# A change to a kernel

A Trainium2 kernel in raw Bass. Each change is traced through the code before it is run; then its result is given, and at the end why.

## The inputs

From the reference program:

~~~python
kernel_name = 'mk_adaln_d1_jaxref_r4_60af2d'
~~~

The reference program's inputs, by name, type and shape:

~~~text
L0_attn_x: float32 [4, 2048, 256]
L0_attn_Wq: float32 [256, 256]
L0_attn_Wk: float32 [256, 256]
L0_attn_Wv: float32 [256, 256]
L0_attn_Wo: float32 [256, 256]
L0_attn_bo: float32 [256]
L0_attn_proj: float32 [16, 64, 16]
L0_ffn_router_prob: float32 [4, 512, 4]
L0_ffn_norm_w: float32 [256]
L0_ffn_norm_b: float32 [256]
L0_ffn_q_w: float32 [256, 256]
L0_ffn_q_b: float32 [256]
L0_ffn_k_w: float32 [256, 256]
L0_ffn_k_b: float32 [256]
L0_ffn_v_w: float32 [256, 256]
L0_ffn_v_b: float32 [256]
L0_ffn_o_w: float32 [256, 256]
L0_ffn_o_b: float32 [256]
L0_c: float32 [4, 256]
L0_wmod: float32 [256, 1536]
~~~

## The kernel

This version passes the check below. Parts that the changes do not touch are left out, as marked.

~~~python
from contextlib import ExitStack
import concourse.bass as bass
from concourse import mybir
F32 = mybir.dt.float32
F32R = mybir.dt.float32r
ALU = mybir.AluOpType
ACT = mybir.ActivationFunctionType
AX = mybir.AxisListType
P = 128
CH = 512
TPC = CH // P
PARTS = ((0, 0), (0, 1), (1, 0))
HP = P // 2
# ... lines 14 to 16 left out
class Chain:
    def __init__(self, eng, sem):
        self.eng, self.sem, self.base, self.n, self.outer = eng, sem, 0, 0, []
    def __call__(self, ins):
        ins.then_inc(self.sem, 1)
        self.n += 1
        self.eng.wait_ge(self.sem, self.base + self.n)
    def enter(self, i, per):
        self.outer.append((self.base, self.n, per))
        self.base, self.n = self.base + self.n + i * per, 0
    def leave(self, trips):
        assert self.n == self.outer[-1][2], self.n
        self.base, n, per = self.outer.pop()
        self.n = n + per * trips
def adaln_block(nc, x, Wq, Wk, Wv, Wo, bo, proj, norm_w, norm_b, q_w, q_b, k_w, k_b, v_w, v_b, o_w, o_b,
                cond, wmod, out):
    B, T, D = x.shape
    NH, NM, DK = proj.shape
    H2N, EXPERTS = 8, 4
    DH = D // H2N
    KD = D // P
    NT, NC = T // P, T // CH
    GR = NH * NM // P
    assert NC == EXPERTS and NT == NC * TPC and KD == 2 and GR == 8
# ... lines 41 to 43 left out
    width = [D >> e for e in range(EXPERTS)]
    expert = (3, 1, 0, 2)
    slot_of = {e: s for s, e in enumerate(expert)}
    results = (3, 2, 1, 0)
    stages = [[(0, 3)]]
    stages += [[(h, c), (h + 1, c)] for h, c in ((0, 1), (0, 2), (2, 1), (0, 0), (2, 0), (4, 0), (6, 0))]
    units = [unit for stage in stages for unit in stage]
    assert sorted(units) == [(h, c) for h in range(H2N) for c in range(NC) if h * DH < width[c]]
    first_of = [units.index(stage[0]) for stage in stages]
# ... lines 53 to 55 left out
    MAXU = TPC * NC
    SLOTS = len(stages) * STEPS
# ... lines 58 to 62 left out
    LOOK, EARLY = 24, 4
    INSIDE = (NC - 1) * EARLY
    stream = [(0, i, kc) for kc in expert for i in range(TPC)]
    stream += [(u, i, kc) for u in range(1, NU) for i in range(TPC) for kc in range(NC)]
    last_of = {u: p for p, (u, _, _) in enumerate(stream)}
    RECIPROCALS = ((3, 54), (2, 56), (1, 58), (0, 60))
    OUT_SLOTS = {3: 58, 2: 60, 1: 62}
    PER_P = 17
    LAG = 4
    SETUP_BANK = (0, 1, 7, 2, 6, 7, 0, 1)
    PIECES = (1, 2, 3, 4, 5, 6, 7, 10, 12, 14, 16, 18)
    k_scr = nc.dram_tensor("k_scr", (2, D, T), F32, kind="Internal").ap()
    q_scr = nc.dram_tensor("q_scr", (2, D, T), F32, kind="Internal").ap()
    mod_scr = nc.dram_tensor("mod_scr", (B, 4 * D), F32, kind="Internal").ap()
    one_scr = nc.dram_tensor("one_scr", (KS6, T), F32, kind="Internal").ap()
    with ExitStack() as ctx:
        def sb(name, shape, dt=F32, stack=ctx):
            return stack.enter_context(nc.sbuf_tensor(name, shape, dt))
        def sem(name):
            return ctx.enter_context(nc.semaphore(name))
        X = sb("X", [P, NT, D])
        W1T = sb("W1T", [P, 2, KD, 2 * D], F32R)
        WvT = sb("WvT", [P, KD, D])
        WoT = sb("WoT", [P, KD, D])
        WoG, BOG = sb("WoG", [P, KD, D]), sb("BOG", [P, D])
        W2T = sb("W2T", [P, KD, 3 * D])
        OWT = sb("OWT", [P, KD, D])
        OWG = sb("OWG", [P, KD, D])
        PB = sb("PB", [P, 2, 2, CH], F32R)
        MODB = sb("MODB", [P, B, 4, D])
        MODC = sb("MODC", [P, 2, KD, B])
        BO, OBE = sb("BO", [P, D]), sb("OBE", [P, sum(width)])
        COLS = sb("COLS", [P, 5, KD])
        COLM = sb("COLM", [P, 2, 2])
        QBS = sb("QBS", [P, KD])
        ident = sb("ident", [P, P])
        ones = sb("ones", [P, DH])
        minus_half = sb("minus_half", [P, NT])
        STAT = sb("STAT", [P, NT, 6])
        MV = sb("MV", [P, NT, 2])
        VE = sb("VE", [P, NT])
        RSTD = sb("RSTD", [P, NT])
        NEGM, NMR = sb("NEGM", [P, NT]), sb("NMR", [P, NT])
        NW, DW = sb("NW", [P, GR, 32]), sb("DW", [P, GR, 32])
        s0 = ExitStack()
        WN = sb("WN", [P, 8, KD, D], stack=s0)
        PN = sb("PN", [P, GR, P], stack=s0)
        WM = sb("WM", [P, KD, 6 * D], stack=s0)
        CT = sb("CT", [P, KD, B], stack=s0)
        CE = sb("CE", [P, KD, B], stack=s0)
        SC = sb("SC", [P, KD, B], stack=s0)
        GS = sb("GS", [B, 2, 2, D], stack=s0)
        MR = sb("MR", [B, 4, D], stack=s0)
        OB, VBC = sb("OB", [P, D], stack=s0), sb("VBC", [P, KD, P], stack=s0)
        s0.close()
        s1 = ExitStack()
        QOP = sb("QOP", [97, QS6, CH], F32R, stack=s1)
        KOP = sb("KOP", [97, KS6, T], F32R, stack=s1)
        CS = sb("CS", [2 * DH, 2, CH], stack=s1)
        s1.close()
        PHIQ = sb("PHIQ", [P, GR, T])
        s2 = ExitStack()
        XH = sb("XH", [P, 2, D], stack=s2)
        HT = sb("HT", [P, KD, P], stack=s2)
        HTR = sb("HTR", [P, 2, KD, P], F32R, stack=s2)
        QK = sb("QK", [P, 2 * D], stack=s2)
        SQ = sb("SQ", [P, 2 * D], stack=s2)
        N2 = sb("N2", [P, 2, 2 * NH], stack=s2)
        QKT = sb("QKT", [P, 2, 4, P], F32R, stack=s2)
        MXK, MXQ = sb("MXK", [P, NH], stack=s2), sb("MXQ", [P, NH], stack=s2)
        XSK = sb("XSK", [P, NH * NM], stack=s2)
        PK = sb("PK", [P, 2, NH * NM], stack=s2)
        V1 = sb("V1", [P, 2, D], stack=s2)
        STAT1, MV1 = sb("STAT1", [P, 2, 6], stack=s2), sb("MV1", [P, 2, 2], stack=s2)
        VE1, RSTD1 = sb("VE1", [P, 2], stack=s2), sb("RSTD1", [P, 2], stack=s2)
# ... lines 138 to 143 stand in the diff
        TS1 = sb("TS1", [P, 2, 2, CH], stack=s5)
        s5.close()
        X2 = sb("X2", [P, TPC, D])
        XNT = sb("XNT", [P, KD, CH])
        QKS = sb("QKS", [P, 3, 2, CH], F32R)
        XSQ = sb("XSQ", [P, 2, NH * NM])
        MT = sb("MT", [P, 2, CH])
        MXP = sb("MXP", [P, 2, TPC, NC])
        MXN = sb("MXN", [P, 2, 32])
        MXT = sb("MXT", [P, 2, 32])
        s3 = ExitStack()
        NUM = sb("NUM", [P, NC + 1, CH], stack=s3)
        s3.close()
        DENS = sb("DENS", [P, CH])
        KVS = DENS[:].rearrange("p (a j n) -> p a j n", a=2, j=2)
        NUMS = sb("NUMS", [P, 2, CH])
        R = sb("R", [P, TPC, 2, 4, 2])
        RB = sb("RB", [P, TPC, 2, P])
        SUM = sb("SUM", [P, NC + 1, CH])
        PS = ctx.enter_context(nc.psum_tensor("PS", [P, 8, CH], F32))
        def bank(i, n=1):
            return PS[:, i:i + n, :].rearrange("p b n -> p (b n)")
        def out_ps(e):
            if e == 0:
                return bank(2, 2)
            return bank(0) if e == 1 else bank(1)[:, (0 if e == 2 else 4 * width[2]):][:, 0:TPC * width[e]]
        names = """wqk_in wv_in wr_in ct_in wma_in wmb_in modc mr_ok mod_st mod_in vec_in pj_in id0 id_ok nb0 mh_ok mk0
                   wT wT_sb pT pT_sb sig sc_ok mod mod_rows setup_ok
                   x_first x_rest ve1 rstd1 xh xT hT hT_hi hT_lo qk qkv qk_sb sq v_sb n2 qkT qkT_sb qkT_lo xwk xwq xk_sb xq_sb expk expq
                   phik kv n2_half kv_sb eqt kvT phiq gated xb kw_ok
                   den den_sb num num_sb denT rec rb rT mt yps x1
                   ve2 rs3 rstd2 ve3 nmr3 h2 x2 x2T xn_sb qp q_hi q_lo scr0 scr1 scr2 vp v2_sb vb_ok obm
                   q_in0 q_in1 q_in2 q_in3 q_in4 q_in5 kf0 kf1 kf2 kf3 k_in1 k_in2 k_in3 k_in4 k_in5 k_in6 k_in7
                   one_set one_st k_one am am_rd top top_ps top_sb mxt shift0 shift1 shift2 shift3 shift4 shift5
                   sc_b ex pv psum_t den2 cs_up c_out pool_own rcp at at_last base ops fin st0 st1 st2 st3 fin_n dve_own""".split()
        S = {n: sem(n) for n in names}
        q_in = [S[f"q_in{i}"] for i in range(QS6)]
        shift = [S[f"shift{i}"] for i in range(QS6)]
        block = ctx.enter_context(nc.Block())
        xv = x.rearrange("b (c t p) d -> p (b c) t d", p=P, t=TPC)
        ov = out.rearrange("b (c t p) d -> p (b c) t d", p=P, t=TPC)
        scr = [S[f"scr{i}"] for i in range(3)]
        st = [S[f"st{i}"] for i in range(NC)]
        def slot(s):
            return slice(s * TPC, (s + 1) * TPC)
        def blocks(s):
            n0 = 3 * s + (1 if s > slot_of[0] else 0)
            return [(n0 + t, t) for t in ((0, 1, 2, 3) if expert[s] == 0 else (0, 1, 2))]
        def max_bank(p):
            return p % 3
        def kinds(s):
            qk = [("q", s, n) for n, _ in blocks(s)]
            return [("x", s, h) for h in range(2)] + qk[:2] + [("v", s, 0)] + qk[2:] + [("v", s, 1)]
        def depth(s):
            return KD if expert[s] == 0 else 1
        order = [kind for s in range(NC) for kind in kinds(s)]
        place = {kind: i for i, kind in enumerate(order)}
        def ring(kind):
            return 5 + place[kind] % 3
        def freed(b, kind):
            if place[kind] < 3:
                return S["kw_ok"], 6 * (b + 1)
            what, s, i = order[place[kind] - 3]
            if what == "q":
                return S["q_lo"], NQ * b + i + 1
            if what == "v":
                return S["v2_sb"], 2 * (NC * b + s) + i + 1
            return S["xn_sb"], xns(b, s) + depth(s) * (i + 1)
        def xns(b, s):
            return 2 * ((NC + 1) * b + s + (1 if s > slot_of[0] else 0))
        def exps(b, p, n, w, q):
            return 2 * ((NU * b + first_of[p]) * STEPS + n * len(stages[p]) + w) + q + 1
        def score_bank(p, n, w, q):
            return 3 + (exps(0, p, n, w, q) - 1) % 3
        def sums(k):
            return (TS0, TS1)[k % PSUMS // 2][:, k % 2]
        def acc_rows(p):
            return DH * len(stages[p])
# ... lines 222 to 231 left out
        def wait_all(eng, *waits):
            for s_, value in waits:
                eng.wait_ge(s_, value)
        @block.sync
        def _(sp):
# ... lines 237 to 253 left out
            for n, src in enumerate((norm_w, norm_b, q_b, k_b, v_b)):
                sp.dma_start(COLS[:, n], src.rearrange("(k p) -> p k", p=P),
                             allow_slow_non_contiguous=True).then_inc(S["vec_in"], 16)
            for dst, src in ((OB, o_b), (BO, bo)):
                sp.dma_start(dst[:], src.rearrange("(a n) -> a n", a=1).broadcast_to([P, D])).then_inc(S["vec_in"], 16)
# ... lines 259 to 263 left out
            sp.dma_start(MODB[:].rearrange("p b m d -> p (b m d)"),
                         mod_scr.rearrange("(a b) n -> a (b n)", a=1).broadcast_to([P, B * 4 * D])).then_inc(S["mod_in"], 16)
            sp.wait_ge(S["one_set"], 1)
            for i in range(KS6):
                sp.dma_start(one_scr[i:i + 1, :].rearrange("o (p n) -> (o p) n", n=DH), ones[0:T // DH, :]
                             ).then_inc(S["one_st"], 16)
            sp.wait_ge(S["one_st"], 16 * KS6)
            def load_q(b, u):
                h, c = units[u]
                for r, half in ((0, 0), (32, 1), (64, 0)):
                    sp.dma_start(QOP[r:r + DH, u % QS6].bitcast(F32),
                                 q_scr[half, h * DH:(h + 1) * DH, c * CH:(c + 1) * CH]).then_inc(q_in[u % QS6], 16)
            def batch(b, last):
                for s in range(NC):
                    e = expert[s]
                    for n, t in blocks(s):
                        dst, j = (k_scr, t) if t < 2 else (q_scr, t - 2)
                        sp.wait_ge(S["q_lo"], NQ * b + n + 1)
                        if s > 0 and t == 0:
                            sp.wait_ge(S["num"], 2 * NC * (b + 1))
                            for r, half in ((0, 0), (32, 0), (64, 1)):
                                sp.dma_start(KOP[r:r + DH, 0, e * CH:(e + 1) * CH].bitcast(F32),
                                             QKS[0:DH, n % 3, half].bitcast(F32)).then_inc(S[f"kf{e}"], 16)
                        for half in range(2):
                            sp.dma_start(dst[half, j * P:(j + 1) * P, e * CH:(e + 1) * CH],
# ... lines 289 to 291 left out
                    if s == 0:
                        sp.wait_ge(S["num"], 2 * NC * (b + 1))
                        for r, half in ((0, 0), (32, 0), (64, 1)):
                            sp.dma_start(KOP[r:r + DH, 0, e * CH:(e + 1) * CH].bitcast(F32),
                                         k_scr[half, 0:DH, e * CH:(e + 1) * CH]).then_inc(S[f"kf{e}"], 16)
# ... lines 297 to 301 left out
                def load_k(h):
                    for r, half in ((0, 0), (32, 0), (64, 1)):
                        sp.dma_start(KOP[r:r + DH, h % KS6].bitcast(F32),
                                     k_scr[half, h * DH:(h + 1) * DH, :]).then_inc(S[f"k_in{h}"], 16)
                def load_shift(u):
                    sp.wait_ge(S["mxt"], (NU - 1) * b + u)
                    for g in range(4):
                        dst = QOP[96:97, u % QS6, :].bitcast(F32).rearrange("o (t g n) -> o t g n", t=TPC, g=4)[:, :, g]
                        sp.dma_start(dst, MXT[32 * g:32 * g + TPC, u % 2, :]).then_inc(shift[u % QS6], 16)
# ... lines 311 to 314 left out
                for p, stage in enumerate(stages):
# ... lines 316 to 318 left out
                    if p < len(stages) - 1:
# ... lines 320 to 326 left out
                for k, e in enumerate(results):
# ... lines 328 to 342 left out
        def _(pool):
# ... lines 344 to 347 left out
            g.affine_select(out=ident[:], in_=ident[:], compare_op=ALU.not_equal, fill=1.0, base=0,
# ... lines 349 to 370 left out
            def norms(b, t, par):
                wait_all(pool, (S["sq"], b * NT + t + 1))
                sq = SQ[:].rearrange("p (h d) -> p h d", d=DK)
                for i, w in enumerate((8, 4, 2)):
# ... lines 375 to 390 left out
            def gated_output(b):
# ... lines 392 to 394 left out
                g.tensor_tensor(WoG[:], WoT[:], gate.broadcast_to([P, KD, D]), ALU.mult).then_inc(S["gated"], 1)
                g.tensor_tensor(BOG[:], BO[:], gate.rearrange("p o d -> p (o d)"), ALU.mult).then_inc(S["gated"], 1)
            def with_bias(b, t):
                wait_all(pool, (S["gated"], 2 * (b + 1)))
                g.tensor_tensor(X[:, t], X[:, t], BOG[:], ALU.add).then_inc(S["xb"], 1)
            def batch(b):
                def tile(t, par, at):
                    n = b * NT + t
                    if at >= 2:
                        wait_all(pool, (S["kv"], n - 1))
                    wait_all(pool, (S["expk"], n + 1))
                    g.tensor_scalar(PK[:, par], XSK[:], FAVOR_EPS, PHI, ALU.add, ALU.mult).then_inc(S["phik"], 1)
                    if at < NT - 1:
                        norms(b, t + 1, 1 - par)
                    if at < NT - 2:
                        low_h(b, t + 2)
                    if at == LAG:
                        gated_output(b)
                    if at >= LAG:
                        with_bias(b, t - LAG)
                    if at < NT - 3:
                        rsqrt_tile(b, t + 3, 1 - par)
                        first_norm(b, t + 3, 1 - par, at + 3)
                over_tiles(tile)
                for t in range(NT - LAG, NT):
                    with_bias(b, t)
                def halves(s, h):
                    return slice(s * TPC + 2 * h, s * TPC + 2 * h + 2)
                def deviations(s, h):
                    cols, n = halves(s, h), 2 * (NC * b + s) + h + 1
                    wait_all(pool, (S["ve2"], n))
                    g.tensor_tensor(RSTD[:, cols], VE[:, cols], minus_half[:, cols], ALU.pow).then_inc(S["rstd2"], 1)
                def deviations_again(s, h):
                    cols, n = halves(s, h), 2 * (NC * b + s) + h + 1
                    wait_all(pool, (S["ve3"], 2 * n))
                    g.tensor_tensor(RSTD[:, cols], VE[:, cols], minus_half[:, cols], ALU.pow).then_inc(S["rs3"], 1)
                    wait_all(pool, (S["rs3"], n))
                    g.tensor_tensor(NMR[:, cols], NEGM[:, cols], RSTD[:, cols], ALU.mult).then_inc(S["nmr3"], 1)
                for s in range(NC):
                    deviations(s, 0)
                    deviations(s, 1)
                    deviations_again(s, 0)
                    deviations_again(s, 1)
                own_g = Chain(pool, S["pool_own"])
                own_g.enter(b, PER_P)
                gate = MODB[:, bass.ds(b, 1), 3, :]
                own_g(g.tensor_tensor(OWG[:], OWT[:], gate.broadcast_to([P, KD, D]), ALU.mult))
                def output_base(e, step, t0, t1):
                    m = width[e]
                    some = slice(slot_of[e] * TPC + t0, slot_of[e] * TPC + t1)
                    if step == 0:
                        own_g(g.tensor_tensor(Hh[:, some, 0:m], Hh[:, some, 0:m], OBE[:, sum(width[:e]):sum(width[:e + 1])]
                                              .rearrange("p (o d) -> p o d", o=1).broadcast_to([P, t1 - t0, m]), ALU.add))
                    elif step == 1:
                        own_g(g.tensor_tensor(Hh[:, some], Hh[:, some], gate.broadcast_to([P, t1 - t0, D]), ALU.mult))
                    else:
                        g.tensor_tensor(X[:, some], X[:, some], Hh[:, some], ALU.add).then_inc(S["base"], 1)
                for e in results[:2]:
                    wait_all(pool, (S["x2"], NT * b + TPC * (slot_of[e] + 1)))
                    for h in range(2):
                        for step in range(3):
                            output_base(e, step, 2 * h, 2 * h + 2)
                pieces = [(e, step, 2 * h) for e in results[2:] for h in range(2) for step in range(3)]
                for k in range(SLOTS):
                    stage = stages[k // STEPS]
                    if k == 0:
                        pool.wait_ge(*stored(b, NQ - 2))
                    pool.wait_ge(S["ex"], exps(b, k // STEPS, k % STEPS, len(stage) - 1, 1))
                    if k >= PSUMS:
                        pool.wait_ge(S["den2"], SLOTS // 2 * b + (k - PSUMS) // 2 + 1)
                    pair = PR[:, k % 2, 0:len(stage)]
                    g.tensor_tensor(sums(k)[:, 0:len(stage)], pair[:, :, 0], pair[:, :, 1], ALU.add
                                    ).then_inc(S["psum_t"], 1)
                    if k in PIECES:
                        e, step, t0 = pieces[PIECES.index(k)]
                        output_base(e, step, t0, t0 + 2)
# ... lines 471 to 477 stand in the diff
            for b in range(B):
                prelude(b)
                batch(b)
        @block.scalar
        def _(act):
            a = nc.scalar
            act.wait_ge(S["nb0"], 1)
            for h0 in (0, 1, 2, 3, 8, 9, 10, 11):
                r, c = h0 % 2 * NM, (h0 // 8 * 4 + h0 % 4) * DK
                act.dma_start(PN[r:r + NM, h0 // 2:h0 // 2 + 3:2, c:c + DK],
                              proj[h0:h0 + 5:4].rearrange("b m d -> m b d")).then_inc(S["pj_in"], 16)
            act.wait_ge(S["ct_in"], 16 * KD)
            a.activation(CE[:], CT[:], ACT.Exp, scale=-1.0).then_inc(S["sig"], 1)
            act.wait_ge(S["modc"], 1)
            def modulated(b, t, at):
                n = b * NT + t
                waits = [(S["xT"], n + 1)]
                if at >= 1:
                    waits.append((S["qkv"], n))
                wait_all(act, *waits)
                for k in range(KD):
                    a.activation(HT[:, k], bank(5)[:, D + k * P:D + (k + 1) * P], ACT.Identity,
                                 bias=MODC[:, 0, k, bass.ds(b, 1)], scale=MODC[:, 1, k, bass.ds(b, 1)]
                                 ).then_inc(S["hT"], 1)
                    a.activation(HTR[:, 0, k], bank(5)[:, D + k * P:D + (k + 1) * P], ACT.Identity,
                                 bias=MODC[:, 0, k, bass.ds(b, 1)], scale=MODC[:, 1, k, bass.ds(b, 1)]
                                 ).then_inc(S["hT_hi"], 1)
            def project(b, t, at):
                n = b * NT + t
                act.wait_ge(S["qk"], n + 1)
                if at >= 1:
                    act.wait_ge(S["qkT"], n)
                a.activation(QK[:], bank(4), ACT.Copy).then_inc(S["qk_sb"], 1)
            def squares(b, t, at):
                n = b * NT + t
                if at >= 1:
                    act.wait_ge(S["n2"], n)
                act.wait_ge(S["qk_sb"], n + 1)
                a.activation(SQ[:], QK[:], ACT.Square).then_inc(S["sq"], 1)
            def transposed(b, t, at):
                n = b * NT + t
                act.wait_ge(S["qkT"], n + 1)
                if at >= 1:
                    act.wait_ge(S["xwq"], n)
                a.activation(QKT[:, 0].rearrange("p a n -> p (a n)"), bank(4), ACT.Copy).then_inc(S["qkT_sb"], 1)
            def values_out(b, t, par, at):
                n = b * NT + t
                act.wait_ge(S["qkv"], n + 1)
                if at >= 2:
                    act.wait_ge(S["kv"], n - 1)
                a.activation(V1[:, par], bank(5)[:, 0:D], ACT.Copy).then_inc(S["v_sb"], 1)
            def query_features(b, t, half, at_bank=6):
                if b + t + half == 0:
                    act.wait_ge(S["setup_ok"], 1)
                    act.wait_ge(S["mod_st"], 16)
                wait_all(act, (S["eqt"], 2 * (b * NT + t) + half + 1))
                a.activation(PHIQ[:, half * 4:half * 4 + 4, bass.ds(t * P, P)],
                             bank(at_bank).rearrange("p (g n) -> p g n", g=4), ACT.Copy, bias=FAVOR_EPS * PHI,
                             scale=PHI).then_inc(S["phiq"], 1)
            def prelude(b):
                modulated(b, 0, 0)
                project(b, 0, 0)
                squares(b, 0, 0)
                transposed(b, 0, 0)
                values_out(b, 0, 0, 0)
                modulated(b, 1, 1)
            def batch(b):
                def tile(t, par, at):
                    n = b * NT + t
                    if at < NT - 1:
                        project(b, t + 1, at + 1)
                    act.wait_ge(S["xk_sb"], n + 1)
                    a.activation(XSK[:], XSK[:], ACT.Exp).then_inc(S["expk"], 1)
                    if at < NT - 1:
                        squares(b, t + 1, at + 1)
# ... lines 553 to 576 left out
                def spread(s, h):
# ... lines 578 to 583 left out
                    a.activation(RB[:, two].rearrange("p i j (g d) -> p (i j g) d", d=DK),
                                 src.broadcast_to([P, 4 * 2 * 4, DK]), ACT.Copy).then_inc(S["rb"], 1)
                def centred(s, h):
# ... lines 587 to 590 left out
                    for i in (2 * h, 2 * h + 1):
                        t = s * TPC + i
                        a.activation(X2[:, i, 0:m], Hh[:, t, 0:m], ACT.Identity, bias=NMR[:, t:t + 1],
# ... lines 594 to 605 left out
                def second_values(s, h):
                    act.wait_ge(S["vp"], 2 * (NC * b + s) + h + 1)
                    t = expert[s] * TPC + 2 * h
# ... lines 609 to 645 left out
                def upper_rows(p):
                    rows = acc_rows(p)
                    act.wait_ge(S["pv"], SLOTS * b + STEPS * (p + 1))
                    if p >= 1:
                        act.wait_ge(S["fin_n"], len(stages) * b + p)
                    a.activation(CS[0:rows, 0], PS[2 * DH:2 * DH + rows, 6, :], ACT.Copy).then_inc(S["cs_up"], 1)
                    act.wait_ge(S["den2"], SLOTS // 2 * b + STEPS // 2 * (p + 1))
                    if p >= 1:
                        act.wait_ge(S["c_out"], len(stages) * b + p)
                    a.activation(CS[0:rows, 1], PS[2 * DH:2 * DH + rows, 7, :], ACT.Copy).then_inc(S["cs_up"], 1)
                act.wait_ge(S["top_ps"], b + 1)
                a.activation(QOP[96:97, 0, :], PS[96:97, 7, :], ACT.Copy).then_inc(S["top_sb"], 1)
                for k in range(SLOTS):
# ... lines 659 to 664 left out
                    for w in range(len(stages[p])):
# ... lines 666 to 671 left out
                upper_rows(len(stages) - 1)
# ... lines 673 to 675 left out
        def finish(dve, v, b, p, j):
            h, c = stages[p][0]
            z = NC if h >= 4 else c
            r, rows = h % 4 * DH, acc_rows(p)
            dve.wait_ge(S["cs_up"], 2 * (len(stages) * b + p) + j + 1)
            dst = (NUM, SUM)[j]
            v.tensor_tensor(dst[r:r + rows, z], PS[0:rows, 6 + j, :], CS[0:rows, j], ALU.add
                            ).then_inc(S[("fin_n", "c_out")[j]], 1)
        @block.vector
        def _(dve):
            v = nc.vector
            own = Chain(dve, S["dve_own"])
            dve.wait_ge(S["sig"], 1)
            own(v.tensor_scalar_add(CE[:], CE[:], 1.0))
            own(v.reciprocal(SC[:], CE[:]))
            v.tensor_tensor(SC[:], SC[:], CT[:], ALU.mult).then_inc(S["sc_ok"], 1)
            def scores_weight(w):
                dve.wait_ge(S["wT"], w + 1)
                src = bank(w).rearrange("p (k n) -> p k n", k=KD)
                for k in range(KD):
# ... lines 696 to 698 left out
                    for j in range(2):
                        own(v.tensor_scalar(hi[:, j], sk[:, j], QS, None, ALU.mult))
# ... lines 701 to 704 left out
                        else:
                            own(low)
# ... lines 707 to 712 left out
            def first_set_up():
                scores_weight(0)
                scores_weight(1)
                for j in range(2):
                    dve.wait_ge(S["pT"], j + 1)
                    own(v.tensor_copy(PB[:, 0, j], bank(2 + j)))
                    own(v.tensor_tensor(PB[:, 1, j], bank(2 + j), PB[:, 0, j].bitcast(F32), ALU.subtract))
                dve.wait_ge(S["mod"], 1)
                fm = bank(6)[:, 0:2 * KD * B].rearrange("p (m k b) -> p m k b", m=2, k=KD)
                own(v.tensor_copy(MODC[:, 0], fm[:, 0]))
                v.tensor_scalar(MODC[:, 1], fm[:, 1], 1.0, None, ALU.add).then_inc(S["modc"], 1)
                weight(2)
            def second_set_up():
                dve.wait_ge(S["vec_in"], 16 * 7)
                for k in range(KD):
                    v.tensor_copy(VBC[:, k], COLS[:, 4, k:k + 1].broadcast_to([P, P])).then_inc(S["vb_ok"], 1)
                dve.wait_ge(S["mod_rows"], 1)
                own(v.tensor_copy(MR[:].rearrange("b m d -> b (m d)"), PS[0:B, 0:2].rearrange("b q n -> b (q n)")))
                own(v.tensor_scalar(MR[:, 2], MR[:, 2], 1.0, None, ALU.add))
                gate, t0, t1 = MR[:, 0:4:3], GS[:, 0], GS[:, 1]
                own(v.tensor_scalar(t0, gate, 0.0, 2.0, ALU.is_ge, ALU.mult))
                own(v.tensor_scalar(t0, t0, -1.0, None, ALU.add))
                own(v.scalar_tensor_tensor(t1, gate, -1.0, gate, ALU.mult, ALU.max))
# ... lines 736 to 738 left out
            def third_set_up():
# ... lines 740 to 742 left out
                for e in (2, 3):
                    own(v.tensor_copy(COLM[0:width[e], e - 2], COLS[0:width[e], 0:2, 0]))
                own(v.tensor_scalar(QBS[:], COLS[:, 2], SCALE, None, ALU.mult))
                own(v.memset(NW[:], 0.0))
                own(v.memset(DW[:], 0.0))
                dve.wait_ge(S["obm"], 1)
                for e in range(EXPERTS):
                    o, m = sum(width[:e]), width[e]
                    own(v.tensor_tensor(OBE[:, o:o + m], bank(3)[:, o:o + m], OB[:, 0:m], ALU.add))
# ... lines 752 to 754 left out
            def statistics(tiles, srcs, signal, negated=False):
                for t, src in zip(tiles, srcs):
                    v.bn_stats(STAT[:, t], src).then_inc(S["dve_own"], 1)
                    own.n += 1
                wait_all(dve, (S["dve_own"], own.base + own.n))
                for t in tiles:
                    v.bn_aggr(MV[:, t], STAT[:, t]).then_inc(S["dve_own"], 1)
                    own.n += 1
                dve.wait_ge(S["dve_own"], own.base + own.n)
# ... lines 764 to 767 left out
            def mark(ins):
                ins.then_inc(S["dve_own"], 1)
                own.n += 1
                return own.base + own.n
# ... lines 772 to 799 left out
            def shifted(src, mx, dst, counted, signal):
                dve.wait_ge(S["dve_own"], counted)
                v.tensor_tensor(heads(dst), heads(src),
                                mx[:].rearrange("p (h o) -> p h o", o=1).broadcast_to([P, NH, NM]),
                                ALU.subtract).then_inc(signal, 1)
            def batch(b):
# ... lines 806 to 840 left out
                own(v.memset(MXN[:], 0.0))
                def maxima(p0, p1):
                    for p in range(p0, min(p1, NU * MAXU)):
# ... lines 844 to 847 left out
                        if p == last_of[u]:
                            dve.wait_ge(S["am_rd"], NU * MAXU * b + p + 1)
                            if u == 0:
                                v.tensor_reduce(MXN[:, 0, 0:TPC], MXP[:, 0], AX.X, ALU.max, negate=True
# ... lines 852 to 855 left out
                            own(v.tensor_reduce(MXN[:, u % 2, 0:TPC], MXP[:, u % 2], AX.X, ALU.max, negate=True))
# ... lines 857 to 859 left out
                def halves(s, h):
                    return range(s * TPC + 2 * h, s * TPC + 2 * h + 2)
                def reciprocals(s):
# ... lines 863 to 866 left out
                    for j in range(2):
                        v_ins = v.tensor_scalar(R[:, :, j], bank(0).rearrange("p (i q n) -> p i q n", i=TPC, q=4)
                                                [:, :, :, 2 * j:2 * j + 2], FAVOR_EPS, None, ALU.add)
                        counted = mark(v_ins)
                    dve.wait_ge(S["dve_own"], counted)
                    v.reciprocal(R[:], R[:]).then_inc(S["rec"], 1)
                def merged(s, h):
                    g, cols = NC * b + s, slice(2 * P * h, 2 * P * (h + 1))
                    dve.wait_ge(S["rT"], 2 * g + h + 1)
                    dve.wait_ge(S["num_sb"], 2 * g + 2)
                    if s > 0:
                        dve.wait_ge(S["yps"], 2 * (g - 1) + h + 1)
                    v.tensor_tensor(MT[:, :, cols], bank(1 + h).rearrange("p (j n) -> p j n", j=2), NUMS[:, :, cols],
                                    ALU.mult).then_inc(S["mt"], 1)
                def residual(s, h):
                    g, two = NC * b + s, slice(s * TPC + 2 * h, s * TPC + 2 * h + 2)
                    if s == 0 and h == 0:
                        dve.wait_ge(S["xb"], NT * (b + 1))
                    dve.wait_ge(S["yps"], 2 * g + h + 1)
                    v.tensor_tensor(X[:, two], bank(3 + h).rearrange("p (t d) -> p t d", t=2), X[:, two], ALU.add
                                    ).then_inc(S["x1"], 1)
                def statistics_of_x(s, h):
                    dve.wait_ge(S["x1"], 2 * (NC * b + s) + h + 1)
                    statistics(halves(s, h), [X[:, t] for t in halves(s, h)], "ve2")
                def modulated(s, h):
                    if b + s + h == 0:
                        dve.wait_ge(S["mod_in"], 16)
                    dve.wait_ge(S["rstd2"], 2 * (NC * b + s) + h + 1)
                    counted = [mark(v.scalar_tensor_tensor(Hh[:, t], X[:, t], MV[:, t, 0:1], MODB[:, b, 2, :],
                                                           ALU.subtract, ALU.mult)) for t in halves(s, h)]
                    for t, count in zip(halves(s, h), counted):
                        dve.wait_ge(S["dve_own"], count)
                        v.scalar_tensor_tensor(Hh[:, t], Hh[:, t], RSTD[:, t:t + 1], MODB[:, b, 1, :], ALU.mult,
                                               ALU.add).then_inc(S["h2"], 1)
                def statistics_of_h(s, h):
                    dve.wait_ge(S["h2"], TPC * (NC * b + s) + 2 * h + 2)
                    statistics(halves(s, h), [Hh[:, t] for t in halves(s, h)], "ve3", negated=True)
                def low_parts(s, some):
                    for n, t in some:
                        dve.wait_ge(S["q_hi"], NQ * b + n + 1)
                        v.scalar_tensor_tensor(QKS[:, n % 3, 1], bank(ring(("q", s, n))), qk_bias(t),
                                               QKS[:, n % 3, 0].bitcast(F32), ALU.add, ALU.subtract
                                               ).then_inc(S["q_lo"], 1)
                for it in range(NC + 3):
                    first, second, third = it < NC, 0 <= it - 1 < NC, 0 <= it - 2 < NC
                    if it >= 4:
                        maxima((it - 4) * EARLY, (it - 3) * EARLY)
                    if first:
                        reciprocals(it)
                    if second:
                        modulated(it - 1, 1)
                    if third:
                        low_parts(it - 2, blocks(it - 2)[:2])
                    if first:
                        merged(it, 0)
                    if second:
                        statistics_of_h(it - 1, 0)
                    if first:
                        merged(it, 1)
                    if second:
                        statistics_of_h(it - 1, 1)
                    if first:
                        residual(it, 0)
                    if third:
                        low_parts(it - 2, blocks(it - 2)[2:])
                    if first:
                        statistics_of_x(it, 0)
                        residual(it, 1)
                        statistics_of_x(it, 1)
                        modulated(it, 0)
                maxima((NC - 1) * EARLY, LOOK)
                for k in range(SLOTS):
                    p0 = LOOK + k * 4
                    if k % STEPS == 1 and k > STEPS:
                        p = k // STEPS - 1
                        maxima(p0, p0 + 1)
                        finish(dve, v, b, p, 0)
                        maxima(p0 + 1, p0 + 2)
                        finish(dve, v, b, p, 1)
                        maxima(p0 + 2, p0 + 4)
# ... lines 947 to 963 stand in the diff
                src = out_ps(e).rearrange("p (t d) -> p t d", t=TPC)
                dve.wait_ge(S["ops"], b * NC + k + 1)
                dve.wait_ge(S["base"], 2 * (b * NC + k + 1))
                v.tensor_tensor(X[:, slot(s), 0:m], src, X[:, slot(s), 0:m], ALU.add).then_inc(S["fin"], 1)
            def begin(b):
                dve.wait_ge(S["x_first"], 16 * (b + 1))
                first_statistics(b, 0, 0)
                first_statistics(b, 1, 1)
            def begun(b):
                low_qk(b, 0)
            def tail(b, following):
                if following is not None:
                    begin(following)
                finish(dve, v, b, len(stages) - 1, 0)
                if following is not None:
                    first_statistics(following, 2, 0)
# ... lines 980 to 987 stand in the diff
                result(b, NC - 1)
                wait_all(dve, (S["fin"], NC * (b + 1)))
                if following is not None:
                    begun(following)
            begin(0)
            first_set_up()
            first_statistics(0, 2, 0)
            second_set_up()
            begun(0)
            third_set_up()
            for b in range(B):
                batch(b)
                tail(b, b + 1 if b < B - 1 else None)
        @block.tensor
        def _(pe):
            mm, tr = nc.tensor.matmul, nc.tensor.transpose
            pe.wait_ge(S["id_ok"], 1)
            def weight_transposes(w):
                for k in range(KD):
                    for e in range(KD):
                        last = tr(bank(SETUP_BANK[w])[:, k * D + e * P:k * D + (e + 1) * P], WN[:, w, e, k * P:(k + 1) * P],
                                  ident[:])
                last.then_inc(S["wT"], 1)
            def first_set_up():
                pe.wait_ge(S["wqk_in"], 32)
                weight_transposes(0)
                weight_transposes(1)
                pe.wait_ge(S["pj_in"], 8 * 16)
                for j in range(2):
                    for q in range(4):
                        last = tr(bank(2 + j)[:, q * P:(q + 1) * P], PN[:, q // 2 * 4 + 2 * j + q % 2], ident[:])
                    last.then_inc(S["pT"], 1)
                pe.wait_ge(S["wma_in"], 16)
                pe.wait_ge(S["sc_ok"], 1)
                for m in range(2):
                    for e in range(KD):
                        o = (m * KD + e) * B
                        for k in range(KD):
                            last = mm(bank(6)[:, o:o + B], WM[:, k, m * D + e * P:m * D + (e + 1) * P], SC[:, k],
                                      start=k == 0, stop=k == KD - 1)
                last.then_inc(S["mod"], 1)
                pe.wait_ge(S["wv_in"], 16)
                weight_transposes(2)
            def modulation_rows():
                pe.wait_ge(S["wmb_in"], 16)
                pe.wait_ge(S["wT_sb"], 2)
                for q in range(2):
                    for k in range(KD):
                        last = mm(PS[0:B, q, :], SC[:, k], WM[:, k, (q + 1) * CH:(q + 2) * CH], start=k == 0, stop=k == KD - 1)
                last.then_inc(S["mod_rows"], 1)
            def second_set_up():
                pe.wait_ge(S["wr_in"], 16 * 5)
                pe.wait_ge(S["modc"], 1)
                weight_transposes(3)
                weight_transposes(4)
                pe.wait_ge(S["wT_sb"], 3)
                weight_transposes(5)
            def third_set_up():
                pe.wait_ge(S["mr_ok"], 1)
                weight_transposes(6)
                weight_transposes(7)
                pe.wait_ge(S["wT_sb"], 8)
                pe.wait_ge(S["vb_ok"], KD)
                for e in range(EXPERTS):
                    o, m = sum(width[:e]), width[e]
                    ks, rows = range(KD if e == 0 else 1), min(width[e], P)
                    for k in ks:
                        last = mm(bank(3)[:, o:o + m], VBC[0:rows, k], OWT[0:rows, k, 0:m], start=k == 0,
                                  stop=k == len(ks) - 1)
                last.then_inc(S["obm"], 1)
            def x_transposes(b, t, par, at):
                n = b * NT + t
                pe.wait_ge(S["xh"], n + 1)
                if at >= 1:
                    pe.wait_ge(S["v_sb"], n)
# ... lines 1063 to 1065 left out
            def project(b, t, at):
# ... lines 1067 to 1070 left out
                for m, (x_, w_) in enumerate(PARTS):
# ... lines 1072 to 1096 left out
            def feature_scores(n, at, base, o, ready, free):
                if at >= 1:
                    pe.wait_ge(S[free], n)
                for j in range(2):
                    for m, (x_, w_) in enumerate(PARTS):
                        for r in range(2):
                            rows = slice(HP * r, HP * r + HP)
                            last = mm(bank(base + r)[:, 2 * P * j:2 * P * (j + 1)], QKT[rows, x_, 2 * j + o],
                                      PB[rows, w_, j, 2 * P * r:2 * P * (r + 1)], start=m == 0,
# ... lines 1106 to 1118 left out
            def batch(b, following):
# ... lines 1120 to 1149 left out
                def maxima(p0, p1):
                    for p in range(p0, min(p1, NU * MAXU)):
# ... lines 1152 to 1163 left out
                        mm(bank(max_bank(p)), QOP[0:96, u % QS6, i * P:(i + 1) * P],
                           KOP[0:96, h % KS6, kc * CH:(kc + 1) * CH], start=True, stop=True
                           ).then_inc(S["am"], 1)
                def sums_of(s):
                    if s > 0:
                        pe.wait_ge(S["rec"], NC * b + s)
                    pe.wait_ge(S["phiq"], 2 * (NT * b + TPC * (s + 1)))
                    for j in range(2):
                        for q in range(4):
                            last = mm(bank(0)[32 * q:32 * q + 32, :], DW[:, 4 * j + q],
                                      PHIQ[:, 4 * j + q, s * CH:(s + 1) * CH], start=j == 0, stop=j == 1,
                                      tile_position=(0, 32 * q))
                    last.then_inc(S["den"], 1)
                def numerators(s, j):
                    if s > 0:
                        pe.wait_ge(S["mt"], 2 * (NC * b + s - 1) + j + 1)
                    for q in range(4):
                        last = mm(bank(1 + j)[32 * q:32 * q + 32, :], NW[:, 4 * j + q],
                                  PHIQ[:, 4 * j + q, s * CH:(s + 1) * CH], start=True, stop=True,
                                  tile_position=(0, 32 * q))
                    last.then_inc(S["num"], 1)
                def sums_turned(s):
                    pe.wait_ge(S["den_sb"], NC * b + s + 1)
                    for i in range(TPC):
# ... lines 1188 to 1210 left out
                def second_transposes(s, h):
                    pe.wait_ge(S["x2"], TPC * (NC * b + s) + 2 * h + 2)
# ... lines 1213 to 1264 left out
                def output(k):
                    e = results[k]
                    m = width[e]
                    pe.wait_ge(S["at"], len(RECIPROCALS) * b + [z for z, _ in RECIPROCALS].index(e) + 1)
                    rows = min(m, P)
# ... lines 1270 to 1272 left out
                    for i in range(TPC):
                        o = out_ps(e)[:, i * m:(i + 1) * m]
                        last = mm(o, NUM[0:rows, e, i * P:(i + 1) * P],
                                  OWG[0:rows, 0, 0:m], start=True, stop=True)
# ... lines 1277 to 1287 left out
                def values(k):
                    p, n = k // STEPS, k % STEPS
                    if n == 0 and p > 0:
                        pe.wait_ge(S["fin_n"], len(stages) * b + p)
                    pe.wait_ge(S["ex"], exps(b, p, n, len(stages[p]) - 1, 1))
                    for q in range(2):
                        for w, (h, _) in enumerate(stages[p]):
                            r = 64 * q + 32 * w
                            last = mm(PS[r:r + DH, 6, :], V2[:, 2 * n + q, h * DH:(h + 1) * DH], PR[:, k % 2, w, q],
                                      start=n == 0, stop=n == STEPS - 1, tile_position=(0, r))
                    last.then_inc(S["pv"], 1)
                def denominators(m):
                    p, n = 2 * m // STEPS, 2 * m % STEPS
                    pe.wait_ge(S["psum_t"], SLOTS * b + 2 * m + 2)
                    if n == 0 and p > 0:
                        pe.wait_ge(S["c_out"], len(stages) * b + p)
                    for q in range(2):
                        for w in range(len(stages[p])):
                            r = 64 * q + 32 * w
                            last = mm(PS[r:r + DH, 7, :], ones[:], sums(2 * m + q)[:, w], start=n == 0,
# ... lines 1308 to 1313 left out
                for i in range(TPC):
# ... lines 1315 to 1319 left out
                for k in range(SLOTS):
                    p0 = LOOK + 4 * k
                    for i in range(4):
                        maxima(p0 + i, p0 + i + 1)
                        if i // 2 < len(stages[k // STEPS]):
# ... lines 1325 to 1329 left out
                    for i, e in enumerate(results[:-1]):
# ... lines 1331 to 1334 left out
                def last_output(i):
# ... lines 1336 to 1338 left out
                    pe.wait_ge(S["at_last"], TPC * b + i + 1)
                    return mm(o, NUM[:, NC, tok], OWG[:, 1], start=False, stop=True)
                pe.wait_ge(S["ex"], 2 * NU * STEPS * (b + 1))
                pe.wait_ge(S["at"], len(RECIPROCALS) * (b + 1))
# ... lines 1343 to 1348 left out
                for i in range(1, TPC):
# ... lines 1350 to 1385 left out
~~~

## The check

Each version is built for the chip and then run in the instruction-level simulator with its race detector on. The run must end, and the outputs must be finite and agree with the reference within bounds. A version can fail by a data race, a semaphore race, a deadlock, NaN or inf, wrong values, a read of memory that it has not written, or a refusal by the build. The simulator fills memory that was never written with NaN and refuses most reads of bytes that still belong to an earlier tile. The race detector takes semaphore waits and drains, with what follows from them, as order. Queue order serves between TensorE's matmuls and transposes, except in the row-tile case below; on another engine it does not order a compute instruction's write after an earlier compute instruction's read, whatever the distance. It also counts as data races, when nothing orders them, two engines on one PSUM bank and 32-partition quadrant, reads included; two matmuls from different row tiles of one tiling mode into one bank and quadrant; and two Pool instructions in which different Q7 cores both read or both write the same 16 partitions, the cores being counted from each operand's start partition. A wait on an engine's compute instruction covers its earlier compute instructions. Most reads of SBUF or PSUM bytes last written under another tensor's name are refused, padding included.

## Change 1, to the kernel above

~~~diff
--- before.py
+++ after.py
@@ -138,6 +138,8 @@
         s2.close()
         V2 = sb("V2", [P, KT, D])
         Hh = sb("Hh", [P, NT, D])
+        TURN = Hh[:, NT - TPC:NT - TPC + 2].rearrange("p t d -> p (t d)")
+        ONE = Hh[:, NT - 1, 0:CH // DH]
         s5 = ExitStack()
         PR = sb("PR", [P, 2, 2, 2, CH], stack=s5)
         TS0 = sb("TS0", [P, 2, 2, CH], stack=s5)
@@ -471,7 +473,7 @@
                     for i, (z, at) in enumerate(RECIPROCALS):
                         if k == at + 1:
                             rows = min(width[z], P)
-                            wait_all(pool, (S["rcp"], TPC * (len(RECIPROCALS) * b + i + 1)))
+                            wait_all(pool, (S["rcp"], len(RECIPROCALS) * b + i + 1))
                             g.tensor_tensor(NUM[0:rows, z], NUM[0:rows, z], SUM[0:rows, z], ALU.mult
                                             ).then_inc(S["at"], 1)
                 own_g.leave(B)
@@ -947,17 +949,20 @@
                     else:
                         maxima(p0, p0 + 4)
                     for z, at in RECIPROCALS:
-                        if k in (at, at + 1):
-                            if k == at:
-                                dve.wait_ge(S["c_out"], len(stages) * b + len(stages) - 2)
-                            for q in (2 * (k - at), 2 * (k - at) + 1):
-                                divide_part(z, q).then_inc(S["rcp"], 1)
+                        if k == at:
+                            dve.wait_ge(S["c_out"], len(stages) * b + len(stages) - 2)
+                            dve.wait_ge(S["base"], 2 * NC * (b + 1))
+                            sums_divided(z).then_inc(S["rcp"], 1)
                     for i, e in enumerate(results[:-1]):
                         if k == OUT_SLOTS[e]:
                             result(b, i)
-            def divide_part(z, q):
-                part = SUM[0:min(width[z], P) if z < NC else P, z, q * P:(q + 1) * P]
-                return v.reciprocal(part, part)
+            def sums_divided(z):
+                rows = min(width[z], P) if z < NC else P
+                own(v.transpose(TURN[0:rows], SUM[0:rows, z]))
+                own(v.reciprocal(ONE[0:rows], TURN[0:rows].rearrange("p (n k) -> p n k", k=DH)[:, :, 0]))
+                own(v.tensor_copy(TURN[0:rows].rearrange("p (n k) -> p n k", k=DH),
+                                  ONE[0:rows].rearrange("p (n o) -> p n o", o=1).broadcast_to([rows, CH // DH, DH])))
+                return v.transpose(SUM[0:rows, z], TURN[0:rows])
             def result(b, k):
                 e = results[k]
                 s, m = slot_of[e], width[e]
@@ -980,8 +985,8 @@
                 finish(dve, v, b, len(stages) - 1, 1)
                 dve.wait_ge(S["c_out"], len(stages) * (b + 1))
                 dve.wait_ge(S["fin_n"], len(stages) * (b + 1))
+                own(sums_divided(NC))
                 for q in range(TPC):
-                    own(divide_part(NC, q))
                     part = slice(q * P, (q + 1) * P)
                     v.tensor_tensor(NUM[:, NC, part], NUM[:, NC, part], SUM[:, NC, part], ALU.mult
                                     ).then_inc(S["at_last"], 1)
~~~

### Trace

1. The diff, hunk by hunk.
   - Hunk 1 names two views of Hh. TURN is slots NT-4 and NT-3, flattened to 512 fp32. ONE is the first CH/DH = 16 elements of slot NT-1.
   - Hunk 2 changes Pool's wait on rcp from TPC counts per result to one count.
   - Hunk 3 replaces eight-way `divide_part` calls with one `sums_divided(z)` at k == at. It adds a DVE wait on base, and the body is transpose, reciprocal, copy, transpose through TURN and ONE.
   - Hunk 4 calls `own(sums_divided(NC))` once in the tail, in place of four chained reciprocals.

2. Sizes. With D = 256, T = 2048 and H2N = 8: DH = 32, NT = 16, width = [256, 128, 64, 32]. The stages hold 1 + 14 = 15 units, so NU = 15 if it counts the units, and MAXU = 16. `stream` then has 16 + 14·16 = 240 entries. STEPS stands in a left-out line; eight stages, KT blocks in pairs and slots up to 60 agree with 8, so SLOTS = 64.

3. Are the values right? Each SUM row group of 32 partitions comes from `ones[:]`, so all 32 rows of a head hold the same sum. The block transpose gives TURN[i, 32n+k] = SUM[k, 32n+i], which is constant in k. Column k = 0 is inverted into ONE[i, n], copied to all 32 k, and transposed back. Then SUM[j, 32n+i] = 1/sum for every j. Row counts 32, 64, 128, 128 and 128 are whole blocks, and 512 is a multiple of 32. The Trainium skill gives the VectorE transpose as 32x32 blocks, SBUF to SBUF. The arithmetic holds.

4. Does TURN hit live Hh data? Slot index 3 is expert 2. ACT reads Hh in `centred`, and Pool rewrites and reads it in `output_base`. Pool waits on x2 at NT·b + 16 for e = 2 before its pieces, so ACT's reads of slot 3 are before Pool's. Pool raises base twice per expert, eight times per batch. The DVE wait `S["base"], 2 * NC * (b + 1)` is 8 for b = 0. The last Pool piece is issued at k = 18 and DVE asks at k = 54, so there is no cycle, and every Pool access of Hh is ordered before TURN's first write.

5. Does the next batch's start collide in the tail? `begin(following)` runs before `sums_divided(NC)` and writes buffers of s2, which share bytes with V2 and Hh. Sum of s2 in bytes: XH 2048, HT 1024, HTR 2048, QK 2048, SQ 2048, N2 256 (NH = 16), QKT 4096, MXK and MXQ 128, XSK 4096, PK 8192, V1 2048, which makes 28032. STAT1 48, MV1 16, VE1 and RSTD1 16 bring it to 28112. V2 takes 16384 and Hh slot 12 starts at 16384 + 12288 = 28672. The regions are 560 bytes apart, which small padding does not close. ONE at slot 15 is higher still. TURN and ONE keep the name Hh and are written before each read.

6. Counts on rcp. DVE gives one increment per z, four per batch. Pool waits for 4b + i + 1 at k = at + 1: 1, 2, 3, 4 for b = 0. The increment sits on the last transpose, which writes SUM, and its wait covers the earlier DVE instructions. These match. The tail uses no rcp.

7. Inside one `sums_divided(z)`: `own(v.transpose(TURN...))` waits before the reciprocal reads TURN. `own(v.reciprocal(...))` waits before the copy rewrites TURN, and `own(v.tensor_copy(...))` waits before the final transpose reads TURN and writes SUM. The three inner edges are closed.

8. Between two calls, is the final read of TURN ordered before the next call's write of TURN? The last instruction is `return v.transpose(SUM[0:rows, z], TURN[0:rows])` with only `.then_inc(S["rcp"], 1)`; DVE never waits on rcp. The first call is k = 54, z = 3, rows 0–31. The second is k = 56, z = 2, rows 0–63, and opens with `own(v.transpose(TURN[0:rows], SUM[0:rows, z]))`, a write of the same bytes. The wait of `own` comes after that write.

9. What DVE does between them, by hand. At k = 54, p0 = 24 + 216 = 240 and `maxima` is bounded by 240, so it is empty. OUT_SLOTS are 58, 60 and 62, so `result` is not called. At k = 55, 55 % 8 = 7 and `maxima(244, 248)` is empty; no reciprocal falls there. At k = 56, `maxima` is empty again. The two waits there are c_out ≥ 8b + 6, met by the finish at k = 49, and base ≥ 8(b + 1), met by Pool pieces that Pool raises without any wait on the k = 54 transpose. Neither implies that this transpose has completed.

10. Does queue order serve instead? The check states that on an engine other than TensorE it does not order a write after an earlier read, at any distance. So the read at k = 54 and the write at k = 56 are unordered. If STEPS were another value, a `finish` between them would wait on cs_up, whose visible lines wait on pv, fin_n, den2 and c_out of earlier stages, not on rcp.

11. The later pairs. From k = 56 to 58, `finish(…, 6, …)` at 57 waits on cs_up; the printed lines of `upper_rows` do not wait on rcp or at. At k = 58 `result(b, 0)` waits on ops, which follows PE's wait on at and so covers the first division, but it stands after the division of z = 1. At k = 60, `own` waits at 58 cover the 56 transpose, while the final one of 58 is covered only if ops from `result` implied it; ops of the first result needs only the z = 3 entry. The tail's call follows `dve.wait_ge(S["c_out"], 8(b+1))`; the finish of stage 7 was issued after the k = 60 transpose, so that wait covers it.

12. The removed code divided in place and had no shared scratch, so this hazard is new. Space is unchanged, and no PSUM bank is touched by the new lines.

13. Weighing. Values, rcp counts, base ordering and the overlap with s2 close. The unordered reuse of TURN from k = 54 to k = 56 is present on every schedule and comes first in batch 0. The forecast is a data race on Hh between two VectorE transposes.

Verdict before the run: it fails with a data race (chance of passing: 13 in 100).

### Result

The version failed with a data race.

~~~text
RaceCondition: Single-core race (core 0)
WRITE(Hh) without proper synchronization with prior op READ(Hh) which is DVE instruction #663, but this WRITE is only synchronized with DVE instructions through #662.
Prior Instruction I-9809 : DVE StreamTranspose wait:S[dve_own]>=237 out=[dt.float32@SUM_set+1536:[[2560, 32], [1, 512]]] in=[dt.float32@Hh_set+3072:[[4096, 32], [1, 512]]]  update:S[rcp]++1
Current Instruction I-9812 : DVE StreamTranspose wait:S[base]>=8 out=[dt.float32@Hh_set+3072:[[4096, 64], [1, 512]]] in=[dt.float32@SUM_set+1024:[[2560, 64], [1, 512]]]  update:S[dve_own]++1
~~~

## Trying a fix

Steps 8 to 10 already found this. DVE #663, I-9809, is the final `v.transpose(SUM[0:rows, z], TURN[0:rows])` of k = 54; I-9812 is the opening TURN write of k = 56, ordered only through #662. A repair can make DVE wait for the earlier rcp increments before each reuse, which also closes the k = 58 and k = 60 pairs.

~~~diff
--- before.py
+++ after.py
@@ -949,6 +949,8 @@
                     else:
                         maxima(p0, p0 + 4)
-                    for z, at in RECIPROCALS:
+                    for i, (z, at) in enumerate(RECIPROCALS):
                         if k == at:
+                            if i > 0:
+                                dve.wait_ge(S["rcp"], len(RECIPROCALS) * b + i)
                             dve.wait_ge(S["c_out"], len(stages) * b + len(stages) - 2)
                             dve.wait_ge(S["base"], 2 * NC * (b + 1))
~~~

Before call i of a batch, rcp must reach 4b + i, exactly the calls already issued, so the wait cannot block on later work and every earlier TURN read is complete. The first call follows the previous tail's `own`, and the tail follows the c_out wait. No count or space changes. The remaining risk is a fault hidden behind this one, likely in the handover of Hh bytes to the next batch. Chance of passing: 86 in 100.

The patched version passed the check.

The run confirms that the wait on `rcp` closes the reuses of TURN at k = 56, 58 and 60; it was not run on a chip. It cures the fault and keeps the change's scratch. "before each reuse" is too wide: the tail's reuse rests on `c_out`, without `rcp`. "The first call follows the previous tail's `own`" is false for batch 0, which has no previous tail.

## Why change 1 failed

The rule that decides the case is the check's: queue order on DVE does not order a write after an earlier read, so the wait must cover the last reader of TURN before the next call writes it. The removed `divide_part` kept each part in its own SUM columns, so no two divisions of one batch shared bytes.

Whether a chip would be harmed is not settled: the Trainium skill's VectorE page measures stale same-engine reads after writes, while the hazard here is a write after a read.

The trace in hindsight. The forecast was right. Step 8 decided it, naming the exact pair, and steps 9 and 10 hold. Step 1 is false at "eight-way `divide_part` calls": `2 * (k - at), 2 * (k - at) + 1` over two slots gives q = 0 to 3, four parts per result. Step 2 inferred STEPS = 8 without its line, and step 5 rested on a left-out KT and unseen padding. The pairs 56 to 58 and 58 to 60, weighed in step 11, were not reported; the patched version orders them by the same wait. The tail has no wait on `rcp` there and passed, which agrees with step 11 on `c_out`. No second fault appeared.

To carry over. When an in-place VectorE operation becomes a multi-step one through shared scratch, check that a wait, direct or implied by another, orders the next call's first write after the previous call's last read, not only that the steps inside one call are chained.
